# A change to a kernel

A Trainium2 kernel in raw Bass. Each change is traced through the code before it is run; then its result is given, and at the end why.

## The inputs

From the reference program:

~~~python
kernel_name = 'mk_pixart_seq_d4_seqx_r4_d05e4d'
~~~

The reference program's inputs, by name, type and shape:

~~~text
x: float32 [2, 1024, 256]
ctx_1024: float32 [2, 64, 256]
cond_1024: float32 [2, 256]
L0_xcond_Wq: float32 [256, 256]
L0_xcond_bq: float32 [256]
L0_xcond_Wkv: float32 [256, 512]
L0_xcond_bkv: float32 [512]
L0_xcond_Wp: float32 [256, 256]
L0_xcond_bp: float32 [256]
L0_xcond_Wss_q: float32 [256, 512]
L0_xcond_bss_q: float32 [512]
L0_xcond_Wss_kv: float32 [256, 512]
L0_xcond_bss_kv: float32 [512]
L1_xcond_ln_gamma: float32 [256]
L1_xcond_ln_beta: float32 [256]
L1_xcond_Wq: float32 [256, 256]
L1_xcond_Wk: float32 [256, 256]
L1_xcond_Wv: float32 [256, 256]
L1_xcond_router_W: float32 [768, 3]
L1_xcond_router_b: float32 [3]
L1_xcond_e_w1: float32 [3, 768, 512]
L1_xcond_e_b1: float32 [3, 512]
L1_xcond_e_w2: float32 [3, 512, 256]
L1_xcond_e_b2: float32 [3, 256]
L1_xcond_gate_w1: float32 [768, 256]
L1_xcond_gate_b1: float32 [256]
L1_xcond_gate_w2: float32 [256, 256]
L1_xcond_gate_b2: float32 [256]
L1_xcond_out_w: float32 [256, 256]
L1_xcond_out_b: float32 [256]
L2_xcond_W_mod: float32 [256, 1536]
L2_xcond_b_mod: float32 [1536]
L2_xcond_W_qkv: float32 [256, 768]
L2_xcond_b_qkv: float32 [768]
L2_xcond_W_proj: float32 [256, 256]
L2_xcond_b_proj: float32 [256]
L2_xcond_W_qc: float32 [256, 256]
L2_xcond_b_qc: float32 [256]
L2_xcond_W_kvc: float32 [256, 512]
L2_xcond_b_kvc: float32 [512]
L2_xcond_W_cproj: float32 [256, 256]
L2_xcond_b_cproj: float32 [256]
L2_xcond_W_mlp1: float32 [256, 1024]
L2_xcond_b_mlp1: float32 [1024]
L2_xcond_W_mlp2: float32 [1024, 256]
L2_xcond_b_mlp2: float32 [256]
L3_xcond_w_ada: float32 [256, 2304]
L3_xcond_b_ada: float32 [2304]
L3_xcond_w_qkv: float32 [256, 768]
L3_xcond_b_qkv: float32 [768]
L3_xcond_w_so: float32 [256, 256]
L3_xcond_b_so: float32 [256]
L3_xcond_w_q: float32 [256, 256]
L3_xcond_b_q: float32 [256]
L3_xcond_w_kv: float32 [256, 512]
L3_xcond_b_kv: float32 [512]
L3_xcond_w_co: float32 [256, 256]
L3_xcond_b_co: float32 [256]
L3_xcond_w_m1: float32 [256, 2048]
L3_xcond_b_m1: float32 [2048]
L3_xcond_w_m2: float32 [1024, 256]
L3_xcond_b_m2: float32 [256]
~~~

## The kernel

This version passes the check below. Parts that the changes do not touch are left out, as marked.

~~~python
from contextlib import ExitStack
import numpy as np
import concourse.bass as bass
import concourse.mybir as mybir
F32 = mybir.dt.float32
F32R = mybir.dt.float32r
ALU = mybir.AluOpType
ACT = mybir.ActivationFunctionType
X = mybir.AxisListType.X
P = 128
D = 256
KC = D // P
B = 2
# ... lines 14 to 21 left out
S = 64
SHIFT = 64
E = 3
RH = 512
MC = E * RH // P
# ... lines 27 to 37 left out
N_MOD = 38
# ... lines 39 to 41 left out
M_HB = 48
N_MC = 62
# ... lines 44 to 46 left out
C_COND = 118
N_COL = 122
# ... lines 49 to 57 left out
def build(nc, out, g):
    es = ExitStack()
    with es:
        base = (nc.sbuf_base + 63) // 64 * 64
        top = [base]
        def at(name, shape, dt, offset):
            return nc.alloc_sbuf_tensor_at(name, shape, dt, offset=offset)
        def keep(name, shape, dt=F32):
            size = int(np.prod(shape[1:])) * 4
            o = top[0]
            top[0] = o + (size + 31) // 32 * 32
            return at(name, shape, dt, o)
        def region(size):
            o = top[0]
            top[0] += size
            return o
        def sem(name):
            return es.enter_context(nc.semaphore(name))
        ident = keep("ident", [P, P])
# ... lines 77 to 82 left out
        sel3 = keep("sel3", [E, E, P])
        b2 = keep("b2", [E, D])
        vb2 = keep("vb2", [P, D])
        vb3 = keep("vb3", [P, D])
        rb = keep("rb", [P, E])
        colT = keep("colT", [P, N_COL])
        mod2 = keep("mod2", [P, B, N_MC])
        kT2 = keep("kT2", [P, 3, KC, B, S])
        v_ctx2 = keep("v_ctx2", [P, B, 3, HC, 32])
        kw2 = keep("kw2", [P, KC, B, S])
        N_VW = E * RH + D + E
        vw2 = keep("vw2", [S, B, N_VW])
        rc2 = keep("rc2", [P, B, E])
        mod = keep("mod", [P, N_MC])
        v_ctx = keep("v_ctx", [P, 3, HC, 32])
        kw = keep("kw", [P, KC, S])
        kT = keep("kT", [P, 3, KC, S])
# ... lines 100 to 105 stand in the diff
        ve = keep("ve", [P, NB, TB])
        rstd = keep("rstd", [P, NB, TB])
        mx = keep("mx", [P, 2, H])
        mm = keep("mm", [P, 2, T])
        mh = keep("mh", [P, 2, T], F32R)
        fr = keep("fr", [P, 2, TB, 4])
        r1m = keep("r1m", [P, NB, TB])
        lg = keep("lg", [P, NB, TB, E])
        rm = keep("rm", [P, NB, TB])
        RA = region(40 * 1024 + 64)
        RC1 = region(34 * 1024)
        RC2 = region(24 * 1024)
        RF = region(48 * 1024)
        assert top[0] <= nc.sbuf_usable_end, (top[0], nc.sbuf_usable_end)
        K1 = 1024
        def weights(start, items):
            made, o = [], start
            for name, shape in items:
                made.append(at(name, shape, F32, o))
                o += (int(np.prod(shape[1:])) * 4 + 31) // 32 * 32
            return made, o
        (wq0, wp0, w1, wg1, wr, w2, wg2, wout, wv2, wqk2), e0 = weights(RA, [
            ("wq0", [P, KC, D]), ("wp0", [P, KC, D]), ("w1", [P, E, KC, RH]), ("wg1", [P, KC, D]),
            ("wr", [P, KC, E]), ("w2", [P, MC, D]), ("wg2", [P, KC, D]), ("wout", [P, KC, D]),
            ("wv2", [P, KC, D]), ("wqk2", [P, KC, 2 * D])])
        assert e0 <= RC1
        (wproj, wqc, wcp, wm1, wm2, wqkv3, wso, wq3, wco), e1 = weights(RC1, [
            ("wproj", [P, KC, D]), ("wqc", [P, KC, D]), ("wcp", [P, KC, D]), ("wm1", [P, KC, HID]),
            ("wm2", [P, NC_HID, D]), ("wqkv3", [P, KC, 3 * D]), ("wso", [P, KC, D]), ("wq3", [P, KC, D]),
            ("wco", [P, KC, D])])
        assert e1 <= RC2
# ... lines 137 to 150 stand in the diff
        yT = at("yT", [P, NB, KC, BLK], F32, RF)
        qT = at("qT", [P, NB, KC, BLK], F32, RF + 8 * K1)
        oT = at("oT", [P, NB, KC, BLK], F32, RF + 8 * K1)
        ring = at("ring", [P, 4, BLK], F32, RF + 16 * K1)
        kblk = at("kblk", [P, KC, HC, S], F32, RF + 16 * K1)
        rs = at("rs", [P, BLK], F32, RF + 20 * K1)
        m8 = at("m8", [P, 2, H, TOPK], F32, RF + 22 * K1)
        prob = at("prob", [P, 2, 1024], F32, RF + 24 * K1)
        probT = at("probT", [P, 2, HC, P], F32, RF + 32 * K1)
        vx = at("vx", [P, HC, 64], F32, RF + 40 * K1)
        o_tok = at("o_tok", [P, 2, D], F32, RF + 42 * K1)
        wprobT = at("wprobT", [P, 2, HC, P], F32, RF + 32 * K1)
        wkblk = at("wkblk", [P, 2, HC, P], F32, RF + 40 * K1)
        vw = at("vw", [S, N_VW], F32, RC2)
        p1T = at("p1T", [S, NB, BLK], F32, RC2 + 8 * K1)
        gT = at("gT", [P, NB, KC, BLK], F32, RC2 + 12 * K1)
        g1 = [at("g1_0", [P, KC, BLK], F32, RC2 + 20 * K1), at("g1_1", [P, KC, BLK], F32, RF + 44 * K1)]
        p1 = at("p1", [P, NB, TB, S], F32, RF + 24 * K1)
        pT = at("pT", [E, NB, BLK], F32, RF + 26 * K1)
        p_bc = at("p_bc", [P, NB, E, BLK], F32, RF + 32 * K1)
        rT = [at("rT_0", [P, KC, BLK], F32, RF + 44 * K1), at("rT_1", [P, KC, BLK], F32, RC2 + 20 * K1)]
        qx = at("qx", [P, 4, L], F32R, RA)
        kx = at("kx", [P, 4, L], F32R, RA + 16 * K1)
        dense = [at(n, [P, L], F32R, o) for n, o in (("q_hi", RC2 + 8 * K1), ("q_lo", RA + 32 * K1),
                                                     ("k_hi", RC2), ("k_lo", RC2 + 4 * K1))]
        v2 = at("v2", [P, T, H * VS + HD], F32, RC2 + 12 * K1)
        pt = at("pt", [P, 8, L], F32, RF + 16 * K1)
        accS = at("accS", [P, 2, BLK], F32, RF + 8 * K1)
        mt = at("mt", [P, T, P], F32, RF + 12 * K1)
        gate3 = [at("gate3_0", [P, 4, BLK], F32, RA), at("gate3_1", [P, 4, BLK], F32, RF + 16 * K1)]
        up3 = [at("up3_0", [P, 4, BLK], F32, RA + 8 * K1), at("up3_1", [P, 4, BLK], F32, RF + 24 * K1)]
        taken = at("taken", [P, 2, H * S], F32, RA + 16 * K1)
        prob3 = at("prob3", [P, 3, H * S], F32, RA + 24 * K1)
# ... lines 184 to 194 stand in the diff
        ln_turned, hT_ready = sem("ln_turned"), sem("hT_ready")
        q_done, qT_ready = sem("q_done"), sem("qT_ready")
        kblk_ready, s_ready, s_read, p_exp, p_turned, pT_ready = (sem(n) for n in (
            "kblk_ready", "s_ready", "s_read", "p_exp", "p_turned", "pT_ready"))
        ts_ready, ts_read, top_marked, top_sub, top_exp, top_ready, tp_turned, tpT_ready, tpv_done, to_ready, to_turned, toT_ready = (sem(n) for n in (
            "ts_ready", "ts_read", "top_marked", "top_sub", "top_exp", "top_ready", "tp_turned", "tpT_ready", "tpv_done", "to_ready", "to_turned", "toT_ready"))
        pv_done, o_ready, o_turned, oT_ready = sem("pv_done"), sem("o_ready"), sem("o_turned"), sem("oT_ready")
        y_done, yT_ready, y_turned, x_final = sem("y_done"), sem("yT_ready"), sem("y_turned"), sem("x_final")
        p1s_done, p1_sub, p1_exp, p1_ready, p1_turned, p1T_ready = (sem(n) for n in (
            "p1s_done", "p1_sub", "p1_exp", "p1_ready", "p1_turned", "p1T_ready"))
        lg_done, lg_sub, lg_exp, lg_ready, lg_turned, pT_made = (sem(n) for n in (
            "lg_done", "lg_sub", "lg_exp", "lg_ready", "lg_turned", "pT_made"))
        g1_done, g1_ready, g2_done, gT_ready, pbc_done, pbc_ready = (sem(n) for n in (
            "g1_done", "g1_ready", "g2_done", "gT_ready", "pbc_done", "pbc_ready"))
        mt_clear, ot_turned, passed = sem("mt_clear"), sem("ot_turned"), sem("passed")
        h1_done, h1_act, h1_ready, w2_done, rT_ready = (sem(n) for n in (
            "h1_done", "h1_act", "h1_ready", "w2_done", "rT_ready"))
        h2_done, h2_ready, w22_done = sem("h2_done"), sem("h2_ready"), sem("w22_done")
        h3_done, h3_read, h3_ready, w32_done = sem("h3_done"), sem("h3_read"), sem("h3_ready"), sem("w32_done")
        v_done, v_ready, v2_clear = sem("v_done"), sem("v_ready"), sem("v2_clear")
        ring_ready, ring_read, spread_read, hi_ready = (sem(n) for n in ("ring_ready", "ring_read", "spread_read", "hi_ready"))
        st_ready, pt_ready, pv2_done, acc_read, mt_ready = (sem(n) for n in (
            "st_ready", "pt_ready", "pv2_done", "acc_read", "mt_ready"))
        qk3_done, qk3_ready, v3_done, v3_ready, v3_clear = (sem(n) for n in (
            "qk3_done", "qk3_ready", "v3_done", "v3_ready", "v3_clear"))
        wk_ready, ws_ready, ws_read, wp_exp, wp_turned, wpT_ready, wpv_done, wo_ready = (sem(n) for n in (
            "wk_ready", "ws_ready", "ws_read", "wp_exp", "wp_turned", "wpT_ready", "wpv_done", "wo_ready"))
# ... lines 222 to 238 stand in the diff
                n = a.shape[0] // P
                if name in ("L0_xcond_bkv", "L2_xcond_b_kvc", "L3_xcond_b_kv"):
# ... lines 241 to 249 stand in the diff
            sp.dma_start(s_sel[:, :, :, :], g["c_sel"]).then_inc(consts_ld, 16)
            sp.dma_start(k_aug[:, :], g["c_k_aug"]).then_inc(consts_ld, 16)
            sp.dma_start(sel3[:, :, :], g["c_sel3"]).then_inc(consts_ld, 16)
            for tile, name, a, z in ((vb2, "L2_xcond_b_qkv", 2 * D, 3 * D), (vb3, "L3_xcond_b_qkv", 2 * D, 3 * D),
                                     (rb, "L1_xcond_router_b", 0, E)):
                sp.dma_start(tile[:, :], g[name][a:z].unsqueeze(0).broadcast_to([P, z - a])).then_inc(consts_ld, 16)
            for i, name in enumerate(("L0_xcond_bkv", "L2_xcond_b_kvc", "L3_xcond_b_kv")):
                sp.dma_start(s_vb[:, i, :], g[name][D:2 * D].unsqueeze(0).broadcast_to([P, D])).then_inc(consts_ld, 16)
            sp.dma_start(b2[:, :], g["L1_xcond_e_b2"]).then_inc(consts_ld, 16)
            def load_ra():
                for tile, name in ((wq0, "L0_xcond_Wq"), (wp0, "L0_xcond_Wp"), (wg2, "L1_xcond_gate_w2"),
                                   (wout, "L1_xcond_out_w")):
                    sp.dma_start(tile[:, :, :], rows(g[name])).then_inc(ra_ld, 16)
                sp.dma_start(wqk2[:, :, :], rows(g["L2_xcond_W_qkv"][:, 0:2 * D])).then_inc(ra_ld, 16)
                sp.dma_start(wv2[:, :, :], rows(g["L2_xcond_W_qkv"][:, 2 * D:3 * D])).then_inc(ra_ld, 16)
                for e in range(E):
                    sp.dma_start(w1[:, e, :, :], rows(g["L1_xcond_e_w1"][e, 0:D, :])).then_inc(ra_ld, 16)
                sp.dma_start(wg1[:, :, :], rows(g["L1_xcond_gate_w1"][0:D, :])).then_inc(ra_ld, 16)
                sp.dma_start(wr[:, :, :], rows(g["L1_xcond_router_W"][0:D, :])).then_inc(ra_ld, 16)
                sp.dma_start(w2[:, :, :], g["L1_xcond_e_w2"].rearrange("e (k p) n -> p (e k) n", p=P)).then_inc(ra_ld, 16)
            load_ra()
            sp.sem_inc(out_stored, 1)
            with sp.Fori(0, B) as b:
                xb = g["x"][b, :, :]
                sp.wait_ge(out_stored, b * 64 + 1)
                sp.dma_start(x[:, 0:TB, :], xb[SHIFT:SHIFT + BLK, :].rearrange("(t p) d -> p t d", p=P)).then_inc(x_ld[0], 16)
                sp.dma_start(x[:, TB:T - 1, :], xb[SHIFT + BLK:L - SHIFT, :].rearrange("(t p) d -> p t d", p=P)).then_inc(x_ld[1], 16)
                sp.dma_start(x[0:SHIFT, T - 1, :], xb[L - SHIFT:L, :]).then_inc(x_ld[1], 16)
                sp.dma_start(x[SHIFT:P, T - 1, :], xb[0:SHIFT, :]).then_inc(x_ld[1], 16)
                sp.wait_ge(ring_read, b * N_SCORE + N_SCORE)
                sp.wait_ge(pv2_done, b * T * NP + T * NP)
                sp.dma_start(w3a[:, :, :], rows(g["L3_xcond_w_m1"])).then_inc(rc2_ld, 16)
                sp.dma_start(w3b[:, :, :], rows(g["L3_xcond_w_m2"])).then_inc(rc2_ld, 16)
                sp.wait_ge(w32_done, b * NB * NC_HID + NC_HID)
                load_ra()
                ob = out[b, :, :]
                sp.wait_ge(x_final, b * NB + 1)
                sp.dma_start(ob[SHIFT:SHIFT + BLK, :].rearrange("(t p) d -> p t d", p=P), x[:, 0:TB, :]).then_inc(out_stored, 16)
                sp.wait_ge(x_final, b * NB + 2)
                sp.dma_start(ob[SHIFT + BLK:L - SHIFT, :].rearrange("(t p) d -> p t d", p=P), x[:, TB:T - 1, :]).then_inc(out_stored, 16)
                sp.dma_start(ob[L - SHIFT:L, :], x[0:SHIFT, T - 1, :]).then_inc(out_stored, 16)
                sp.dma_start(ob[0:SHIFT, :], x[SHIFT:P, T - 1, :]).then_inc(out_stored, 16)
            sp.wait_ge(out_stored, B * 64 + 1)
            sp.wait_ge(ra_ld, (B + 1) * N_RA)
        @block.tensor
        def _(pe):
# ... lines 296 to 298 left out
                                    start=c == 0, stop=c == KC - 1)
                return ins
            def turn_block(k, src, bank=None):
                bank = 4 * k if bank is None else bank
                for c in range(KC):
# ... lines 304 to 310 stand in the diff
            for v in range(3):
# ... lines 312 to 345 stand in the diff
                    ins = pe.matmul(ps[:, bank, slot * P:(slot + 1) * P], w[:, c, m * P:(m + 1) * P], s_ctxT[:, v, c, :, 0, :],
                                    start=c == 0, stop=c == KC - 1)
                return ins
            for m in range(KC):
                key(0, m, s_kv0, m, 0)
                key(0, KC + m, s_kvc, m, 1)
                key(1, m, s_kv3, m, 2)
                key(1, KC + m, s_k1, m, 2)
                ins = key(2, m, s_v1, m, 2)
            ins.then_inc(set_pe, 1)
            pe.wait_ge(set_dve, 4)
            for i, (bank, w) in enumerate(((3, s_kv0), (6, s_kvc), (7, s_kv3))):
                for b in range(B):
                    for c in range(KC):
                        ins = pe.matmul(ps[:, bank, b * D:(b + 1) * D], s_ctxT[:, i, c, b, :, :].rearrange("p a s -> p (a s)"),
                                        w[:, c, D:2 * D], start=c == 0, stop=c == KC - 1)
            ins.then_inc(set_pe, 1)
            pe.wait_ge(set_dve, 5)
            for i in range(KC):
                for j in range(KC):
                    ins = pe.matmul(ps[:, 0, i * P:(i + 1) * P], s_wqT[:, j, i * P:(i + 1) * P], s_k1T[:, j, :], start=j == 0, stop=j == KC - 1)
            for b in range(B):
                for c in range(KC):
                    lhsT = s_vT[:, c, b * S:(b + 1) * S]
                    st_, sp_ = c == 0, c == KC - 1
                    pe.matmul(ps[0:S, 0, D + b * 4:D + b * 4 + E], lhsT, s_rev[:, c, :], start=st_, stop=sp_)
            for b in range(B):
                for c in range(KC):
                    lhsT = s_vT[:, c, b * S:(b + 1) * S]
                    pe.matmul(ps[0:S, 1, b * D:(b + 1) * D], lhsT, s_gev[:, c, :], start=c == 0, stop=c == KC - 1)
            pe.wait_ge(set_dve, 6)
            for b in range(B):
                for e in range(E):
                    for c in range(KC):
                        lhsT = s_vT[:, c, b * S:(b + 1) * S]
# ... lines 381 to 387 stand in the diff
                    turn_block(k, xhat, bank).then_inc(ln_turned, 1)
                def query(i, k, ln_i, w):
                    pe.wait_ge(hT_ready, b * (2 * N_LN + 2) + ln_i + k + 1)
                    linear(4 * k + 2, w, 0, hT[:, k])
                    linear(4 * k + 3, w, 1, hT[:, k]).then_inc(q_done, 1)
                def residual(i, k, turn, w=None, o_wait=None, src=oT, bank=None):
# ... lines 394 to 398 left out
                    else:
                        bank = 4 * k if bank is None else bank
                        pe.wait_ge(yT_ready, b * 2 * N_RES + 2 * i + k + 1)
                        for t in range(TB):
                            for c in range(KC):
                                ins = pe.transpose(ps[:, bank + t // 2, t % 2 * D + c * P:t % 2 * D + (c + 1) * P],
                                                   yT[:, k, c, t * P:(t + 1) * P], ident[:, :])
                        ins.then_inc(y_turned, 1)
                def context_attention(i):
# ... lines 408 to 419 left out
                    def turn(t):
# ... lines 421 to 423 left out
                        for j in range(HC):
                            ins = pe.transpose(ps[:, 4 + j // 4, j % 4 * P:(j % 4 + 1) * P], prob[:, t % 2, j * P:(j + 1) * P], ident[:, :])
# ... lines 426 to 435 left out
                    def turn_outputs(t):
# ... lines 437 to 439 left out
                        for c in range(KC):
                            ins = pe.transpose(ps[:, 7, t % 2 * D + c * P:t % 2 * D + (c + 1) * P], o_tok[:, t % 2, c * P:(c + 1) * P], ident[:, :])
# ... lines 442 to 548 left out
                def take(sem, n):
# ... lines 550 to 553 left out
                    read_by[place] = sem, n
# ... lines 555 to 605 left out
                def finish(p):
                    bank = take_dve()
                    pe.wait_ge(acc_read, b * NP + p + 1)
                    for j in range(TB):
                        ins = pe.transpose(ps[:, bank, j * P:(j + 1) * P], accS[:, p % 2, j * P:(j + 1) * P], ident[:, :])
# ... lines 611 to 641 left out
                        second = uses[1]
                    if u == 5 and p >= 1:
                        finish(p - 1)
                weigh_values(T * NP - 1)
                finish(NP - 1)
                assert uses == [N_RING, N_SCORE]
# ... lines 648 to 653 stand in the diff
                    residual(2, k, True)
                for k in range(NB):
                    ln(3, k)
                for k in range(NB):
                    query(1, k, 8, wqc)
                context_attention(1)
# ... lines 660 to 849 left out
                        residual(7, 0, True, bank=6)
                    if n >= NC_HID + 2:
                        down(n - 2)
                residual(7, 1, True, bank=0)
        @block.scalar
# ... lines 855 to 875 stand in the diff
                    ins = act.activation(s_crep[:, c, bb, :], colT[:, col:col + 1].broadcast_to([P, P]), ACT.Copy)
            ins.then_inc(set_act, 1)
            act.wait_ge(set_pe, 2)
            for v in (1, 2):
                for c in range(KC):
# ... lines 881 to 886 stand in the diff
                    act.activation(vw2[:, bb, e * RH:(e + 1) * RH], ps[0:S, 2 + bb * E + e, :], ACT.Copy)
                act.activation(vw2[:, bb, MC * P:MC * P + D], ps[0:S, 1, bb * D:(bb + 1) * D], ACT.Copy)
            act.wait_ge(set_dve, 7)
            for bb in range(B):
                ins = act.activation(vw2[:, bb, MC * P + D:MC * P + D + E], ps[0:S, 0, D + bb * 4:D + bb * 4 + E], ACT.Copy)
            ins.then_inc(set_act, 1)
            act.wait_ge(set_pe, 8)
            act.wait_ge(set_act, 4)
            act.wait_ge(set_dve, 7)
            for tile, name in ((wproj, "L2_xcond_W_proj"), (wqc, "L2_xcond_W_qc"), (wcp, "L2_xcond_W_cproj"),
                               (wm1, "L2_xcond_W_mlp1"), (wm2, "L2_xcond_W_mlp2"), (wqkv3, "L3_xcond_w_qkv"),
                               (wso, "L3_xcond_w_so"), (wq3, "L3_xcond_w_q"), (wco, "L3_xcond_w_co")):
                act.dma_start(tile[:, :, :], rows(g[name])).then_inc(rc1_ld, 16)
            with act.Fori(0, B) as b:
                act.wait_ge(begun, b + 1)
                def ln(i, k, cols, bank=None):
                    bank = 4 * k if bank is None else bank
                    act.wait_ge(ln_turned, b * 2 * N_LN + 2 * i + k + 1)
                    for c in range(KC):
                        if cols is None:
                            ins = act.activation(hT[:, k, c, :], ps[:, bank + c, :], ACT.Copy)
# ... lines 908 to 911 left out
                def query(i, k, col):
                    act.wait_ge(q_done, b * 2 * N_Q + 2 * i + k + 1)
                    for c in range(KC):
                        ins = affine(qT[:, k, c, :], ps[:, 4 * k + 2 + c, :], 1.0, colT[:, col + c:col + c + 1])
# ... lines 916 to 921 left out
                def context_attention(i):
# ... lines 923 to 926 left out
                    def copy(t):
# ... lines 928 to 930 left out
                        act.activation(probT[:, t % 2, :, :], ps[:, 4:6, :].rearrange("p a (j q) -> p (a j) q", q=P), ACT.Copy).then_inc(pT_ready, 1)
                    def outputs(t):
                        act.wait_ge(o_turned, u0 + t + 1)
                        act.activation(oT[:, t // TB, :, t % TB * P:(t % TB + 1) * P], ps[:, 7, t % 2 * D:(t % 2 + 1) * D].rearrange("p (c q) -> p c q", c=KC),
                                       ACT.Copy).then_inc(oT_ready, 1)
# ... lines 936 to 956 left out
                for k in range(NB):
                    act.wait_ge(p1_turned, b * NB + k + 1)
                    act.activation(p1T[:, k, :], ps[0:S, 4 * k, :], ACT.Copy).then_inc(p1T_ready, 1)
# ... lines 960 to 967 left out
                for k in range(NB):
                    act.wait_ge(lg_turned, b * NB + k + 1)
                    act.activation(pT[:, k, :], ps[0:E, 4 * k + 3, :], ACT.Copy).then_inc(pT_made, 1)
# ... lines 971 to 981 left out
                def routed(k):
                    act.wait_ge(w2_done, n0 + k * MC + MC)
# ... lines 984 to 986 left out
                for n in range(NB * MC):
# ... lines 988 to 991 left out
                    act.activation(ring[:, n % 4, :], ps[:, n % 4, :], ACT.Silu, bias=mod[:, M_HB + m:M_HB + m + 1]).then_inc(h1_act, 1)
# ... lines 993 to 1004 left out
                def high_parts(c, qk):
                    col = (C_BQ2, C_BK2)[qk] + c
                    affine(dense[2 * qk][:, :], place(), 1.0, colT[:, col:col + 1]).then_inc(hi_ready, 1)
                def spread(p, qk):
                    if qk == 0:
                        act.activation(qx[:, p % 4, :], place(), ACT.Copy).then_inc(spread_read, 1)
# ... lines 1011 to 1019 left out
                def outputs(p):
# ... lines 1021 to 1023 left out
                    act.activation(accS[:, p % 2, :], ps[:, 7, :], ACT.Copy).then_inc(acc_read, 1)
# ... lines 1025 to 1070 left out
                for n in range(NB * NC_HID):
# ... lines 1072 to 1075 left out
                    act.activation(ring[:, n % 4, :], ps[:, n % 4, :], ACT.Gelu_apprx_tanh, bias=colT[:, C_BM1 + m:C_BM1 + m + 1]).then_inc(h2_ready, 1)
# ... lines 1077 to 1092 left out
                def window_copy(u):
# ... lines 1094 to 1096 left out
                    act.activation(wprobT[:, u % 2, :, :], ps[:, 4:6, :].rearrange("p a (j q) -> p (a j) q", q=P), ACT.Copy).then_inc(wpT_ready, 1)
# ... lines 1098 to 1113 left out
                def top_copy(t):
# ... lines 1115 to 1117 left out
                    act.activation(prob3[:, t % 3, :], ps[:, 0:2, :].rearrange("p a n -> p (a n)"), ACT.Copy).then_inc(ts_read, 1)
# ... lines 1119 to 1121 left out
                def turned(t):
                    for half in range(2):
# ... lines 1124 to 1126 left out
                        act.activation(probT[:, t % 2, 4 * half:4 * half + 4, :], ps[:, 2 + half, :].rearrange("p (j q) -> p j q", q=P), ACT.Copy).then_inc(tpT_ready, 1)
                def outputs3(t):
                    act.wait_ge(to_turned, t0 + t + 1)
                    act.activation(oT[:, t // TB, :, t % TB * P:(t % TB + 1) * P], ps[:, 2, 0:D].rearrange("p (c q) -> p c q", c=KC), ACT.Copy).then_inc(toT_ready, 1)
# ... lines 1131 to 1133 left out
                def hidden(n):
# ... lines 1135 to 1141 left out
                    affine(up3[k][:, m % 4, :], ps[:, 5, :], 1.0, colT[:, col:col + 1]).then_inc(h3_read, 1)
# ... lines 1143 to 1187 left out
        @block.vector
        def _(dve):
            steps = [0]
            def link(ins):
                steps[0] += 1
                ins.then_inc(dve_step, 1)
                dve.wait_ge(dve_step, steps[0])
            dve.wait_ge(ctx_ld, 16)
            link(dve.bn_stats(s_st[:, 0:6], s_ctx[:, :]))
            link(dve.bn_aggr(s_st[:, 6:8], s_st[:, 0:6]))
            dve.tensor_scalar(s_st[:, 8:9], s_st[:, 7:8], EPS5, None, ALU.add)
            dve.tensor_scalar(s_st[:, 9:10], s_st[:, 7:8], EPS6, None, ALU.add).then_inc(ctx_var, 1)
            dve.wait_ge(ctx_rstd, 1)
            for v in range(2):
                dve.tensor_scalar(s_xh[:, v, :], s_ctx[:, :], s_st[:, 6:7], s_st[:, 10 + v:11 + v], ALU.subtract, ALU.mult)
# ... lines 1203 to 1215 stand in the diff
                o = M_BG + KC * i
                ins = dve.tensor_tensor(mod2[:, :, o:o + KC], mod2[:, :, m:m + KC],
                                        colT[:, o:o + KC].unsqueeze(1).broadcast_to([P, B, KC]), ALU.mult)
            link(ins)
            dve.wait_ge(set_pe, 2)
            for c in range(KC):
                for b in range(B):
                    for dup in range(2):
                        ins = dve.tensor_scalar(s_ctxT[:, 0, c, b, dup, :], ps[:, 1, c * P + b * S:c * P + (b + 1) * S],
# ... lines 1225 to 1234 stand in the diff
            for m in range(KC):
                for i, (bank, slot, col) in enumerate(((0, m, C_BK0), (0, KC + m, C_BKC), (1, m, C_BK3C))):
                    dve.tensor_scalar(kT2[:, i, m, :, :], ps[:, bank, slot * P:(slot + 1) * P].rearrange("p (b s) -> p b s", b=B),
                                      colT[:, col + m:col + m + 1], None, ALU.add)
                dve.tensor_copy(s_k1T[:, m, :], ps[:, 1, (KC + m) * P:(KC + m + 1) * P])
                ins = dve.tensor_copy(s_vT[:, m, :], ps[:, 2, m * P:(m + 1) * P])
            ins.then_inc(set_dve, 1)
            dve.wait_ge(set_pe, 7)
            for i, bank in enumerate((3, 6, 7)):
                for b in range(B):
                    for odd in range(2):
                        r = slice(S * odd, S * odd + S)
                        ins = dve.tensor_tensor(v_ctx2[r, b, i, :, HD * odd:HD * odd + HD],
                                                ps[r, bank, b * D:(b + 1) * D].rearrange("p (j c) -> p j c", c=2 * HD)[:, :, HD * odd:HD * odd + HD],
                                                s_vb[r, i, :].rearrange("p (j c) -> p j c", c=2 * HD)[:, :, HD * odd:HD * odd + HD], ALU.add)
            ins.then_inc(set_dve, 1)
            dve.wait_ge(set_pe, 8)
            dve.tensor_copy(kw2[:, :, :, :].rearrange("p i b s -> p i (b s)"), ps[:, 0, 0:KC * P].rearrange("p (i n) -> p i n", i=KC)).then_inc(set_dve, 1)
            dve.wait_ge(set_dve, 7)
            dve.wait_ge(set_act, 4)
            dve.wait_ge(dve_step, steps[0])
            with dve.Fori(0, B) as b:
                dve.sem_clear(dve_step)
                steps[0] = 0
                dve.tensor_copy(mod[:, :], mod2[:, b, :])
# ... lines 1260 to 1262 left out
                dve.tensor_copy(rc[:, :], rc2[:, b, :])
                dve.tensor_copy(vw[:, :], vw2[:, b, :]).then_inc(begun, 1)
                dve.wait_ge(begun, b + 1)
                def statistics(i, k):
                    for t in range(TB):
                        ins = dve.bn_stats(st[:, k, t, :], x[:, TB * k + t, :])
                    link(ins)
                    for t in range(TB):
                        ins = dve.bn_aggr(mv[:, k, t, :], st[:, k, t, :])
                    link(ins)
                    dve.tensor_scalar(ve[:, k, :], mv[:, k, :, 1], EPS5 if i < 2 else EPS6, None, ALU.add).then_inc(ve_ready, 1)
# ... lines 1274 to 1278 left out
                def residual(i, k, bank=None):
                    bank = 4 * k if bank is None else bank
                    dve.wait_ge(y_turned, b * 2 * N_RES + 2 * i + k + 1)
                    return dve.tensor_tensor(x[:, TB * k:TB * (k + 1), :].rearrange("p t d -> p (t d)"),
                                             x[:, TB * k:TB * (k + 1), :].rearrange("p t d -> p (t d)"),
                                             ps[:, bank:bank + 2, :].rearrange("p a n -> p (a n)"), ALU.add)
                def residual_norm(i):
                    link(residual(i, 0))
# ... lines 1287 to 1291 left out
                def build_keys(i):
# ... lines 1293 to 1296 left out
                    dve.tensor_copy(vx[:, :, 2 * HD:], ones_ctx[:, :].unsqueeze(1).broadcast_to([P, HC, 64 - 2 * HD])).then_inc(kblk_ready, 1)
                def outputs(t, bank, u0, done, turned, ready):
# ... lines 1299 to 1304 left out
                    dve.tensor_tensor(o_tok[:, t % 2, :].rearrange("p (j a d) -> p j a d", j=HC, a=2), o[:, :, 0:2 * HD].rearrange("p j (a d) -> p j a d", a=2),
                                      r.unsqueeze(3).broadcast_to([P, HC, 2, HD]), ALU.mult).then_inc(ready, 1)
                def context_attention(i):
# ... lines 1308 to 1310 left out
                    def centre(t):
# ... lines 1312 to 1315 left out
                        dve.tensor_tensor(prob[:, t % 2, :].rearrange("p (h s) -> p h s", s=S), heads(t),
                                          mx[:, t % 2, :].unsqueeze(2).broadcast_to([P, H, S]), ALU.subtract).then_inc(s_read, 1)
# ... lines 1318 to 1335 left out
                for k in range(NB):
# ... lines 1337 to 1339 left out
                    dve.tensor_tensor(p1[:, k, :, :], sc, r1m[:, k, :].unsqueeze(2).broadcast_to([P, TB, S]), ALU.subtract).then_inc(p1_sub, 1)
                for k in range(NB):
# ... lines 1342 to 1344 left out
                    dve.tensor_tensor(p1[:, k, :, :], p1[:, k, :, :], r1m[:, k, :].unsqueeze(2).broadcast_to([P, TB, S]), ALU.mult).then_inc(p1_ready, 1)
                for k in range(NB):
# ... lines 1347 to 1350 left out
                    dve.tensor_tensor(lg[:, k, :, :], lg[:, k, :, :], rm[:, k, :].unsqueeze(2).broadcast_to([P, TB, E]), ALU.subtract).then_inc(lg_sub, 1)
                for k in range(NB):
# ... lines 1353 to 1355 left out
                    dve.tensor_tensor(lg[:, k, :, :], lg[:, k, :, :], rm[:, k, :].unsqueeze(2).broadcast_to([P, TB, E]), ALU.mult).then_inc(lg_ready, 1)
                dve.wait_ge(pbc_ready, b * NB + NB)
                n0 = b * NB * MC
                for n in range(NB * MC):
                    dve.wait_ge(h1_act, n0 + n + 1)
                    dve.tensor_tensor(ring[:, n % 4, :], ring[:, n % 4, :], p_bc[:, n // MC, n % MC // 4, :], ALU.mult).then_inc(h1_ready, 1)
# ... lines 1362 to 1381 left out
                def low_parts(c, qk):
                    dve.wait_ge(hi_ready, b * 2 * KC + 2 * c + qk + 1)
                    col = (C_BQ2, C_BK2)[qk] + c
                    dve.scalar_tensor_tensor(dense[2 * qk + 1][:, :], place(), colT[:, col:col + 1], dense[2 * qk][:, :].bitcast(F32),
                                             ALU.add, ALU.subtract).then_inc(ring_read, 1)
# ... lines 1387 to 1396 left out
                def add_maxima(p):
                    dve.tensor_tensor(qx[:, p % 4, :], place(), qx[:, p % 4, :].bitcast(F32), ALU.add).then_inc(ring_read, 1)
# ... lines 1399 to 1449 left out
                def window_centre(u):
# ... lines 1451 to 1455 left out
                    dve.tensor_tensor(prob[:, u % 2, :].rearrange("p (h s) -> p h s", s=P), sc,
                                      mx[:, u % 2, 0:HC].unsqueeze(2).broadcast_to([P, HC, P]), ALU.subtract).then_inc(ws_read, 1)
# ... lines 1458 to 1511 left out
                def add(k, bank):
# ... lines 1513 to 1534 left out
                add(0, 6)
# ... lines 1536 to 1559 left out
                add(1, 2)
                times(7)
                normalise(7, 1)
                for n in range(NC_HID, 2 * NC_HID):
                    times(n)
                    if n == NC_HID + 1:
                        residual(7, 0, 6).then_inc(x_final, 1)
                residual(7, 1, 0).then_inc(x_final, 1)
# ... lines 1568 to 1573 stand in the diff
            pool.tensor_tensor(s_st[:, 10:12], s_st[:, 8:10], minus_half[:, 0:2], ALU.pow).then_inc(ctx_rstd, 1)
            with pool.Fori(0, B) as b:
                def ln(i, blocks=range(NB)):
                    for k in blocks:
                        pool.wait_ge(ve_ready, b * 2 * N_LN + 2 * i + k + 1)
                        pool.tensor_tensor(rstd[:, k, :], ve[:, k, :], minus_half[:, :], ALU.pow).then_inc(rstd_ready, 1)
# ... lines 1580 to 1598 left out
                for u in range(N_UNIT):
# ... lines 1600 to 1604 left out
                    pool.tensor_tensor(wkblk[:, u % 2, :, :], kT3[:, t // TB, c, t % TB * P:(t % TB + 1) * P].unsqueeze(1).broadcast_to([P, HC, P]),
                                       head_mask[:, :].unsqueeze(2).broadcast_to([P, HC, P]), ALU.mult).then_inc(wk_ready, 1)
                ln(6)
                t0 = b * T
                def centre(t):
                    pool.wait_ge(top_marked, t0 + t + 1)
                    sc = prob3[:, t % 3, :].rearrange("p (h s) -> p h s", s=S)
                    pool.tensor_tensor(sc, sc, m8[:, t % 2, :, 0].unsqueeze(2).broadcast_to([P, H, S]), ALU.subtract).then_inc(top_sub, 1)
# ... lines 1613 to 1652 left out
~~~

## The check

Each version is built for the chip and then run in the instruction-level simulator with its race detector on. The run must end, and the outputs must be finite and agree with the reference within bounds. A version can fail by a data race, a semaphore race, a deadlock, NaN or inf, wrong values, a read of memory that it has not written, or a refusal by the build. The simulator fills memory that was never written with NaN and refuses most reads of bytes that still belong to an earlier tile. The race detector takes semaphore waits and drains, with what follows from them, as order. Queue order serves between TensorE's matmuls and transposes, except in the row-tile case below; on another engine it does not order a compute instruction's write after an earlier compute instruction's read, whatever the distance. It also counts as data races, when nothing orders them, two engines on one PSUM bank and 32-partition quadrant, reads included; two matmuls from different row tiles of one tiling mode into one bank and quadrant; and two Pool instructions in which different Q7 cores both read or both write the same 16 partitions, the cores being counted from each operand's start partition. A wait on an engine's compute instruction covers its earlier compute instructions. Most reads of SBUF or PSUM bytes last written under another tensor's name are refused, padding included.

## Change 1, to the kernel above

~~~diff
--- before.py
+++ after.py
@@ -100,6 +100,7 @@
         rc = keep("rc", [P, E])
         x = keep("x", [P, T, D])
         s_sel = at("s_sel", [P, 4, 4, P], F32, top[0])
+        s_mrow = at("s_mrow", [P, 4, 512], F32, top[0] + 8 * 1024)
         hT = keep("hT", [P, NB, KC, BLK])
         st = keep("st", [P, NB, TB, 6])
         mv = keep("mv", [P, NB, TB, 2])
@@ -137,14 +138,14 @@
         (w3a, w3b), e2 = weights(RC2, [("w3a", [P, KC, 2 * HID]), ("w3b", [P, NC_HID, D])])
         assert e2 <= RF
         (s_ss_q, s_ss_kv, s_mod, s_ada, s_kv0, s_q1, s_k1, s_v1, s_ev, s_an, s_gev, s_gan, s_rev, s_ran, s_kvc, s_kv3,
-         s_rows, s_ctx, s_xh, s_ctxT, s_k1T, s_wqT, s_vT, s_crep, s_vb, s_silu, s_st), e3 = weights(RC1, [
+         s_rows, s_ctx, s_xh, s_ctxT, s_k1T, s_wqT, s_vT, s_crep, s_vb, s_silu, s_cond, s_st), e3 = weights(RC1, [
              ("s_ss_q", [P, KC, 2 * D]), ("s_ss_kv", [P, KC, 2 * D]), ("s_mod", [P, KC, 6 * D]),
              ("s_ada", [P, KC, 9 * D]), ("s_kv0", [P, KC, 2 * D]), ("s_q1", [P, KC, D]), ("s_k1", [P, KC, D]),
              ("s_v1", [P, KC, D]), ("s_ev", [P, E, KC, RH]), ("s_an", [P, E, KC, RH]), ("s_gev", [P, KC, D]),
              ("s_gan", [P, KC, D]), ("s_rev", [P, KC, E]), ("s_ran", [P, KC, E]), ("s_kvc", [P, KC, 2 * D]),
              ("s_kv3", [P, KC, 2 * D]), ("s_rows", [P, P]), ("s_ctx", [P, D]), ("s_xh", [P, 3, D]),
              ("s_ctxT", [P, 3, KC, B, 2, S]), ("s_k1T", [P, KC, B * S]), ("s_wqT", [P, KC, D]),
-             ("s_vT", [P, KC, B * S]), ("s_crep", [P, KC, B, P]), ("s_vb", [P, 3, D]), ("s_silu", [P, B * KC]),
+             ("s_vT", [P, KC, B * S]), ("s_crep", [P, KC, B, P]), ("s_vb", [P, 3, D]), ("s_silu", [P, KC, 32]), ("s_cond", [P, KC, 32]),
              ("s_st", [P, 16])])
         assert e3 <= top[0], (e3, top[0])
         xhat = at("xhat", [P, T, D], F32, RF)
@@ -184,11 +185,12 @@
         v3 = at("v3", [P, T, H, 32], F32, RA)
         kT3 = at("kT3", [P, NB, KC, BLK], F32, RA + 16 * K1)
         ps = es.enter_context(nc.psum_tensor("ps", [P, 8, 512], F32))
-        consts_ld, rows_ld, ctx_ld = sem("consts_ld"), sem("rows_ld"), sem("ctx_ld")
+        consts_ld, ident_ld, rows_ld, ctx_ld = sem("consts_ld"), sem("ident_ld"), sem("rows_ld"), sem("ctx_ld")
         s_mod_ld, s_kv_ld, s_l1_ld, rc1_ld = sem("s_mod_ld"), sem("s_kv_ld"), sem("s_l1_ld"), sem("rc1_ld")
         ra_ld, rc2_ld, out_stored = sem("ra_ld"), sem("rc2_ld"), sem("out_stored")
         x_ld = [sem("x_ld0"), sem("x_ld1")]
         set_pe, set_act, set_dve, set_pool = sem("set_pe"), sem("set_act"), sem("set_dve"), sem("set_pool")
+        mrow_done, mrow_copied = sem("mrow_done"), sem("mrow_copied")
         dve_step, ctx_var, ctx_rstd = sem("dve_step"), sem("ctx_var"), sem("ctx_rstd")
         begun = sem("begun")
         ve_ready, rstd_ready, xhat_ready = sem("ve_ready"), sem("rstd_ready"), sem("xhat_ready")
@@ -222,17 +224,15 @@
         block = es.enter_context(nc.Block())
         def rows(a):
             return a.rearrange("(k p) n -> p k n", p=P)
-        @block.sync
-        def _(sp):
-            sp.dma_start(s_ctx[:, :], g["ctx_1024"].rearrange("b s d -> (b s) d")).then_inc(ctx_ld, 16)
-            sp.dma_start(ident[:, :], g["c_ident"]).then_inc(consts_ld, 16)
+        vectors = ("L0_xcond_bss_q", "L0_xcond_bss_kv", "L2_xcond_b_mod", "L3_xcond_b_ada", "L2_xcond_b_proj",
+                   "L2_xcond_b_mlp2", "L3_xcond_b_so", "L3_xcond_b_co", "L3_xcond_b_m2", "L1_xcond_e_b1",
+                   "L1_xcond_gate_b1", "L0_xcond_bq", "L0_xcond_bp", "L0_xcond_bkv", "L1_xcond_ln_gamma",
+                   "L1_xcond_ln_beta", "L1_xcond_gate_b2", "L1_xcond_out_b", "L2_xcond_b_qkv", "L2_xcond_b_qc",
+                   "L2_xcond_b_kvc", "L2_xcond_b_cproj", "L2_xcond_b_mlp1", "L3_xcond_b_qkv", "L3_xcond_b_q",
+                   "L3_xcond_b_kv", "L3_xcond_b_m1", "cond_1024")
+        def load_rows(eng, first, last):
             r = 0
-            for name in ("L0_xcond_bss_q", "L0_xcond_bss_kv", "L2_xcond_b_mod", "L3_xcond_b_ada", "L2_xcond_b_proj",
-                         "L2_xcond_b_mlp2", "L3_xcond_b_so", "L3_xcond_b_co", "L3_xcond_b_m2", "L1_xcond_e_b1",
-                         "L1_xcond_gate_b1", "L0_xcond_bq", "L0_xcond_bp", "L0_xcond_bkv", "L1_xcond_ln_gamma",
-                         "L1_xcond_ln_beta", "L1_xcond_gate_b2", "L1_xcond_out_b", "L2_xcond_b_qkv", "L2_xcond_b_qc",
-                         "L2_xcond_b_kvc", "L2_xcond_b_cproj", "L2_xcond_b_mlp1", "L3_xcond_b_qkv", "L3_xcond_b_q",
-                         "L3_xcond_b_kv", "L3_xcond_b_m1", "cond_1024"):
+            for i, name in enumerate(vectors):
                 a = g[name]
                 if len(a.shape) == 2:
                     a = a.rearrange("e n -> (e n)")
@@ -241,9 +241,23 @@
                     n = KC
                 if name in ("L2_xcond_b_qkv", "L3_xcond_b_qkv"):
                     n = 2 * KC
-                sp.dma_start(s_rows[r:r + n, :], a[0:n * P].rearrange("(n p) -> n p", p=P)).then_inc(rows_ld, 16)
+                if first <= i < last:
+                    eng.dma_start(s_rows[r:r + n, :], a[0:n * P].rearrange("(n p) -> n p", p=P)).then_inc(rows_ld, 16)
                 r += n
             assert r == N_COL
+        @block.sync
+        def _(sp):
+            sp.dma_start(s_ctx[:, :], g["ctx_1024"].rearrange("b s d -> (b s) d")).then_inc(ctx_ld, 16)
+            sp.dma_start(ident[:, :], g["c_ident"]).then_inc(ident_ld, 16)
+            load_rows(sp, 0, 16)
+            for tile, name in ((s_q1, "L1_xcond_Wq"), (s_k1, "L1_xcond_Wk"), (s_v1, "L1_xcond_Wv")):
+                sp.dma_start(tile[:, :, :], rows(g[name])).then_inc(s_l1_ld, 16)
+            for e in range(E):
+                sp.dma_start(s_ev[:, e, :, :], rows(g["L1_xcond_e_w1"][e, D:2 * D, :])).then_inc(s_l1_ld, 16)
+                sp.dma_start(s_an[:, e, :, :], rows(g["L1_xcond_e_w1"][e, 2 * D:3 * D, :])).then_inc(s_l1_ld, 16)
+            for tile, name, part in ((s_gev, "L1_xcond_gate_w1", 1), (s_gan, "L1_xcond_gate_w1", 2),
+                                     (s_rev, "L1_xcond_router_W", 1), (s_ran, "L1_xcond_router_W", 2)):
+                sp.dma_start(tile[:, :, :], rows(g[name][part * D:(part + 1) * D, :])).then_inc(s_l1_ld, 16)
             sp.dma_start(head_mask[:, :], g["c_head_mask"]).then_inc(consts_ld, 16)
             sp.dma_start(ones_ctx[:, :], g["c_ones_ctx"]).then_inc(consts_ld, 16)
             sp.dma_start(ones_win[:, :, :], g["c_ones_win"]).then_inc(consts_ld, 16)
@@ -304,7 +318,7 @@
                     for t in range(TB):
                         ins = pe.transpose(ps[:, bank + c, t * P:(t + 1) * P], src[:, TB * k + t, c * P:(c + 1) * P], ident[:, :])
                 return ins
-            pe.wait_ge(consts_ld, 14 * 16)
+            pe.wait_ge(ident_ld, 16)
             pe.wait_ge(rows_ld, 28 * 16)
             pe.transpose(ps[:, 0, 0:N_COL], s_rows[0:N_COL, :], ident[0:N_COL, 0:N_COL]).then_inc(set_pe, 1)
             pe.wait_ge(set_dve, 1)
@@ -312,34 +326,42 @@
                 for c in range(KC):
                     ins = pe.transpose(ps[:, 1 + v, c * P:(c + 1) * P], s_xh[:, v, c * P:(c + 1) * P], ident[:, :])
             ins.then_inc(set_pe, 1)
+            def as_rows(bank, w512, cond):
+                for c in range(KC):
+                    for i, w in enumerate(w512):
+                        ins = pe.matmul(ps[32 * i:32 * i + 32, bank, 0:w.shape[2]], cond[:, c, :], w[:, c, :], start=c == 0, stop=c == KC - 1)
+                ins.then_inc(mrow_done, 1)
+            def as_columns(bank, r, w512):
+                for q in range(4):
+                    n = 32 * sum(w.shape[2] > P * q for w in w512)
+                    ins = pe.transpose(ps[:, bank, q * P:q * P + n], s_mrow[0:n, r, q * P:(q + 1) * P], ident[0:n, 0:n])
+                return ins
             pe.wait_ge(s_mod_ld, 4 * 16)
             pe.wait_ge(set_act, 1)
-            silu = s_silu[:, :].rearrange("p (b c) -> p c b", c=KC)
-            n = 0
-            for w, chunks in ((s_ss_q, 4), (s_ss_kv, 4), (s_mod, 12), (s_ada, 18)):
-                for m in range(chunks):
-                    for c in range(KC):
-                        ins = pe.matmul(ps[:, 4, n * B:(n + 1) * B], w[:, c, m * P:(m + 1) * P], silu[:, c, :],
-                                        start=c == 0, stop=c == KC - 1)
-                    n += 1
+            lots = [w[:, :, o:min(o + 512, w.shape[2])] for w in (s_ss_q, s_ss_kv, s_mod, s_ada) for o in range(0, w.shape[2], 512)]
+            lots = [lots[0:4], lots[4:8], lots[8:]]
+            for r in range(3):
+                as_rows(4 + r, lots[r], s_silu)
+            for r in range(3):
+                pe.wait_ge(mrow_copied, r + 1)
+                ins = as_columns(4 + r, r, lots[r])
             ins.then_inc(set_pe, 1)
             pe.wait_ge(s_l1_ld, 13 * 16)
             pe.wait_ge(set_act, 2)
-            cond = colT[:, C_COND:C_COND + B * KC].rearrange("p (b c) -> p c b", c=KC)
-            for m in range(MC + KC):
-                for c in range(KC):
-                    w = s_an[:, m // 4, c, m % 4 * P:(m % 4 + 1) * P] if m < MC else s_gan[:, c, (m - MC) * P:(m - MC + 1) * P]
-                    ins = pe.matmul(ps[:, 5, m * B:(m + 1) * B], w, cond[:, c, :], start=c == 0, stop=c == KC - 1)
+            anchor = [s_an[:, e] for e in range(E)] + [s_gan]
+            as_rows(7, anchor, s_cond)
+            pe.wait_ge(mrow_copied, 4)
+            as_columns(7, 3, anchor)
             for b in range(B):
                 for c in range(KC):
-                    ins = pe.matmul(ps[:, 5, 64 + b * 4:64 + b * 4 + E], s_crep[:, c, b, :], s_ran[:, c, :], start=c == 0, stop=c == KC - 1)
+                    ins = pe.matmul(ps[:, 7, 480 + b * 4:480 + b * 4 + E], s_crep[:, c, b, :], s_ran[:, c, :], start=c == 0, stop=c == KC - 1)
             ins.then_inc(set_pe, 1)
+            pe.wait_ge(set_dve, 3)
             for i in range(KC):
                 for j in range(KC):
                     ins = pe.transpose(ps[:, 6, (j * KC + i) * P:(j * KC + i + 1) * P], s_q1[:, i, j * P:(j + 1) * P], ident[:, :])
             ins.then_inc(set_pe, 1)
             pe.wait_ge(s_kv_ld, 3 * 16)
-            pe.wait_ge(set_dve, 3)
             pe.wait_ge(set_act, 3)
             def key(bank, slot, w, m, v):
                 for c in range(KC):
@@ -381,7 +403,6 @@
                         ins = pe.matmul(ps[0:S, 2 + b * E + e, :], lhsT, s_ev[:, e, c, :], start=c == 0, stop=c == KC - 1)
             ins.then_inc(set_pe, 1)
             pe.wait_ge(set_dve, 7)
-            pe.wait_ge(rc1_ld, 9 * 16)
             with pe.Fori(0, B) as b:
                 def ln(i, k, bank=None):
                     pe.wait_ge(xhat_ready, b * 2 * N_LN + 2 * i + k + 1)
@@ -648,6 +669,7 @@
                 for k in range(NB):
                     pe.wait_ge(ring_read, b * N_SCORE + N_SCORE)
                     turn_block(k, xhat).then_inc(ot_turned, 1)
+                pe.wait_ge(rc1_ld, 9 * 16)
                 for k in range(NB):
                     residual(2, k, False, wproj, (hT_ready, b * (2 * N_LN + 2) + 6 + k + 1), hT)
                 for k in range(NB):
@@ -855,21 +877,17 @@
         def _(act):
             def affine(dst, src, scale, bias):
                 return act.activation(dst, src, ACT.Identity, bias=bias, scale=scale)
+            load_rows(act, 16, len(vectors))
             for tile, name in ((s_ss_q, "L0_xcond_Wss_q"), (s_ss_kv, "L0_xcond_Wss_kv"), (s_mod, "L2_xcond_W_mod"),
                                (s_ada, "L3_xcond_w_ada")):
                 act.dma_start(tile[:, :, :], rows(g[name])).then_inc(s_mod_ld, 16)
             for tile, name in ((s_kv0, "L0_xcond_Wkv"), (s_kvc, "L2_xcond_W_kvc"), (s_kv3, "L3_xcond_w_kv")):
                 act.dma_start(tile[:, :, :], rows(g[name])).then_inc(s_kv_ld, 16)
-            for tile, name in ((s_q1, "L1_xcond_Wq"), (s_k1, "L1_xcond_Wk"), (s_v1, "L1_xcond_Wv")):
-                act.dma_start(tile[:, :, :], rows(g[name])).then_inc(s_l1_ld, 16)
-            for e in range(E):
-                act.dma_start(s_ev[:, e, :, :], rows(g["L1_xcond_e_w1"][e, D:2 * D, :])).then_inc(s_l1_ld, 16)
-                act.dma_start(s_an[:, e, :, :], rows(g["L1_xcond_e_w1"][e, 2 * D:3 * D, :])).then_inc(s_l1_ld, 16)
-            for tile, name, part in ((s_gev, "L1_xcond_gate_w1", 1), (s_gan, "L1_xcond_gate_w1", 2),
-                                     (s_rev, "L1_xcond_router_W", 1), (s_ran, "L1_xcond_router_W", 2)):
-                act.dma_start(tile[:, :, :], rows(g[name][part * D:(part + 1) * D, :])).then_inc(s_l1_ld, 16)
             act.wait_ge(set_dve, 2)
-            act.activation(s_silu[:, :], colT[:, C_COND:C_COND + B * KC], ACT.Silu).then_inc(set_act, 1)
+            act.wait_ge(set_pool, 1)
+            cond = colT[:, C_COND:C_COND + B * KC].rearrange("p (b c) -> p c b", c=KC)
+            act.activation(s_silu[:, :, 0:B], cond, ACT.Silu).then_inc(set_act, 1)
+            act.activation(s_cond[:, :, 0:B], cond, ACT.Copy)
             for bb in range(B):
                 for c in range(KC):
                     col = C_COND + bb * KC + c
@@ -881,6 +899,11 @@
                     for dup in range(2):
                         ins = act.activation(s_ctxT[:, v, c, :, dup, :], ps[:, 1 + v, c * P:(c + 1) * P].rearrange("p (b s) -> p b s", b=B), ACT.Copy)
             ins.then_inc(set_act, 1)
+            for r, parts in enumerate((((P, 0, 512),), ((P, 0, 512),), ((64, 0, 256), (32, 256, 512)), ((P, 0, 256), (96, 256, 512)))):
+                act.wait_ge(mrow_done, r + 1)
+                for n, o, z in parts:
+                    ins = act.activation(s_mrow[0:n, r, o:z], ps[0:n, 4 + r, o:z], ACT.Copy)
+                ins.then_inc(mrow_copied, 1)
             act.wait_ge(set_pe, 8)
             for bb in range(B):
                 for e in range(E):
@@ -1203,13 +1226,21 @@
             dve.tensor_copy(s_xh[:, 2, :], s_ctx[:, :]).then_inc(set_dve, 1)
             dve.wait_ge(set_pe, 1)
             dve.tensor_copy(colT[:, :], ps[:, 0, 0:N_COL]).then_inc(set_dve, 1)
-            dve.wait_ge(consts_ld, 14 * 16)
+            dve.wait_ge(consts_ld, 13 * 16)
             dve.tensor_copy(sel[:, :, :, :], s_sel[:, :, :, :])
             link(dve.memset(v_ctx2[:, :, :, :, :], 0.0))
             dve.wait_ge(set_dve, 2)
             dve.wait_ge(set_pe, 3)
-            link(dve.tensor_tensor(mod2[:, :, 0:N_MOD], ps[:, 4, 0:N_MOD * B].rearrange("p (n b) -> p b n", b=B),
-                                   colT[:, 0:N_MOD].unsqueeze(1).broadcast_to([P, B, N_MOD]), ALU.add))
+            def plus_biases(first, bank, lot, lots, chunks):
+                n = lots * chunks
+                rows = ps[:, bank, :].rearrange("p (q i s) -> p s i q", q=4, i=4)
+                return dve.tensor_tensor(mod2[:, :, first:first + n].rearrange("p b (i q) -> p b i q", q=chunks),
+                                         rows[:, 0:B, lot:lot + lots, 0:chunks],
+                                         colT[:, first:first + n].rearrange("p (i q) -> p i q", q=chunks).unsqueeze(1).broadcast_to([P, B, lots, chunks]), ALU.add)
+            plus_biases(0, 4, 0, 4, 4)
+            plus_biases(16, 5, 0, 4, 4)
+            plus_biases(32, 6, 0, 1, 4)
+            link(plus_biases(36, 6, 1, 1, 2))
             for m in SCALES:
                 ins = dve.tensor_scalar(mod2[:, :, m:m + KC], mod2[:, :, m:m + KC], 1.0, None, ALU.add)
             for i, m in enumerate(GATED):
@@ -1225,10 +1256,10 @@
                                                 mod2[:, b, M_SC_KV + c:M_SC_KV + c + 1], mod2[:, b, M_SH_KV + c:M_SH_KV + c + 1], ALU.mult, ALU.add)
             ins.then_inc(set_dve, 1)
             dve.wait_ge(set_pe, 4)
-            dve.tensor_tensor(mod2[:, :, M_HB:N_MC], ps[:, 5, 0:(N_MC - M_HB) * B].rearrange("p (n b) -> p b n", b=B),
-                              colT[:, M_HB:N_MC].unsqueeze(1).broadcast_to([P, B, N_MC - M_HB]), ALU.add)
+            plus_biases(M_HB, 7, 0, E, RH // P)
+            plus_biases(M_HB + MC, 7, E, 1, KC)
             for b in range(B):
-                dve.tensor_tensor(rc2[:, b, :], ps[:, 5, 64 + 4 * b:64 + 4 * b + E], rb[:, :], ALU.add)
+                dve.tensor_tensor(rc2[:, b, :], ps[:, 7, 480 + 4 * b:480 + 4 * b + E], rb[:, :], ALU.add)
             dve.wait_ge(set_pe, 5)
             dve.tensor_copy(s_wqT[:, :, :].rearrange("p j i -> p (j i)"), ps[:, 6, :]).then_inc(set_dve, 1)
             dve.wait_ge(set_pe, 6)
@@ -1568,6 +1599,8 @@
                 dve.wait_ge(x_final, b * NB + NB)
         @block.gpsimd
         def _(pool):
+            pool.memset(s_silu[:, :, :], 0.0)
+            pool.memset(s_cond[:, :, :], 0.0)
             pool.memset(minus_half[:, :], -0.5).then_inc(set_pool, 1)
             pool.wait_ge(set_pool, 1)
             pool.wait_ge(ctx_var, 1)
~~~

### Trace

1. The diff in order.
- A new tensor `s_mrow` [P,4,512] sits at `top[0] + 8 * 1024`, before `hT` is kept.
- In the RC1 setup area, `s_silu` grows to [P,KC,32] and `s_cond` is new.
- New semaphores are `ident_ld`, `mrow_done` and `mrow_copied`.
- The row loads become `load_rows`, split 0..16 on SP and 16..28 on ScalarE. The ident DMA moves to `ident_ld`, and 13 L1 loads move from ScalarE to SP.
- PE waits `ident_ld` instead of `consts_ld`. `as_rows` and `as_columns` use banks 4 to 7, the `set_dve` 3 wait comes earlier, and the router matmul moves to bank 7.
- PE's `rc1_ld` wait moves down to just before `residual(2)`.
- ScalarE waits `set_pool`, writes `s_silu` and `s_cond`, and copies PSUM rows to `s_mrow`.
- DVE waits 13 * 16 and builds `mod2` with `plus_biases`. Pool zeroes `s_silu` and `s_cond`.

2. Does the row count still reach 28 * 16? `vectors` has 28 names: SP issues indices 0 to 15 (16 DMAs), ScalarE 16 to 27 (12 DMAs). The running `r` advances for every name on both calls, so destinations are disjoint and end at `N_COL`. The PE wait is for the full sum.

3. Constants: removing ident leaves 13 increments on `consts_ld`, and DVE waits 13 * 16. PE no longer waits on it directly, but `pe.wait_ge(set_dve, 3)` follows a DVE increment placed after that wait. The order for `sel3` and `b2` is therefore carried through DVE before the loop.

4. Does the setup area fit? In bytes:
- `s_ss_q` to `s_ada`: 4096+4096+12288+18432 = 38912.
- `s_kv0`: 43008. Then `s_q1`, `s_k1`, `s_v1`: 49152.
- `s_ev`, `s_an`: 73728. `s_gev`, `s_gan`: 77824. `s_rev`, `s_ran`: 77888.
- `s_kvc`, `s_kv3`: 86080. `s_rows`, `s_ctx`, `s_xh`: 90688.
- `s_ctxT`: 96832. `s_k1T`, `s_wqT`, `s_vT`: 100928.
- `s_crep`, `s_vb`: 106048. `s_silu`, `s_cond`, `s_st`: 106624.

RC1 to the end is 34+24+48 KiB = 108544, so `assert e3 <= top[0]` holds.

5. Padding columns: Pool's two memsets come before `minus_half ... then_inc(set_pool, 1)`, and ScalarE waits `set_pool` 1 before writing columns 0:B. A wait on a compute instruction covers the engine's earlier compute instructions. PE reads `s_silu` after `set_act` 1 and `s_cond` after `set_act` 2, which comes after the `s_cond` copy. All 32 columns are written and ordered.

6. `as_rows`: widths are 512, 512, three of 512, then 512 four times and 256, ten in all, split 4, 4, 2. Output partitions are 32i..32i+32, with M=32. Each i has its own quadrant, so `start` at c=0 clears only that quadrant, as the Trainium skill's PSUM page describes the zero region. The interleaved groups keep their sums.

7. `as_columns`: for r=2, n is 64 at q=0,1 and 32 at q=2,3. The copies write (64, 0..256) and (32, 256..512), so nothing unwritten is read. For r=3, n is 128, 128, 96, 96, and the copies are P and 96. Transposes overwrite bank 4+r only after `mrow_copied` r+1, hence after ScalarE has read it. The last trip writes columns 384..480 of bank 7, and the router takes 480..488, so they are disjoint.

8. DVE side: the bank view is (q 4, i 4, s 32), so column q*128+i*32+s matches the transposes. `plus_biases(32, 6, 0, 1, 4)` and `(36, 6, 1, 1, 2)` cover indices 32 to 37, so `N_MOD` 38 is complete. `(48, 7, 0, 3, 4)` and `(60, 7, 3, 1, 2)` end at 62. DVE reads bank 6 before `set_dve` 3, and PE now waits for that before its `s_q1` transposes into bank 6. Each instruction has one PSUM input. No cycle appears: `set_dve` 3 needs `set_pe` 3, which needs only ScalarE's copies.

9. Whose bytes lie under `s_mrow`? At `s_sel`, `top[0]` = A. `s_sel` covers A..A+8192 and `s_mrow` covers A+8192..A+16384. The keeps that follow are `hT` (2*2*512*4 = 8192), ending at A+8192, then the small ones. `NB*BLK` is 1024, from the 8 KiB spacing of `yT` and `qT`. `H*S` is 1024, from `prob3` filled by two banks, so H=16.
- `st` 192, `mv` 64, `ve` 32, `rstd` 32, `mx` 128, `mm` 64, `mh` 64, `fr` 128, `r1m` 32, `lg` 96, `rm` 32. The sum is 864.

So RA starts at A+8192+864, and `s_mrow` reaches 7328 bytes into RA. Its row 0 (2048 bytes) covers the small tiles and the first 1184 bytes of RA. Rows 1 to 3 lie wholly in RA.

10. What uses RA during setup? `weights(RA, ...)` puts `wq0` at RA..+2048, `wp0` at +2048..+4096 and `w1` from +4096. SP issues `load_ra()` right after its constant loads, before `sp.Fori`. The printed SP code from `s_ctx` down to that call holds no `wait_ge` at all. These DMAs write all 128 partitions of `wq0`, `wp0` and `w1`.

11. Is there an order with `s_mrow`? ScalarE writes it after `mrow_done` r+1, which rests on `s_mod_ld`, `set_act`, `set_dve` and `set_pool`. PE reads it after `mrow_copied`. None of these follows `ra_ld`, and SP waits on neither `mrow_copied` nor `set_pe`. Both directions are open: the `wq0` DMA may land before, between or after ScalarE's row 0 write and PE's transpose. The L1 loads now ahead of it on SP change timing only, and the Trainium skill says a completion semaphore, not a queue, gives DMA order.

12. What would the values do? If the weights land first, `s_mrow` destroys part of `wq0`, `wp0` and `w1`. If they land between copy and transpose, PE would read bytes written under another name. Either follows from the same missing order, and the write-write pair of ScalarE and DMA is unordered on every schedule.

13. The moved `rc1_ld` wait: PE's first printed use of these tiles is `wproj` in `residual(2)`, directly after the new wait. The earlier loop lines are left out. On ScalarE the load still follows `set_pe` 8, so PE's reads of `s_ss_q` and `s_ada` are over.

14. Weighing: banks, counts, padding and setup space close. The certain fault is the overlap of `s_mrow` with RA, whose early loads nothing orders against ScalarE's copies or PE's transposes. The forecast is a data race report, with a refused read under another name as the less likely first message.

Verdict before the run: it fails with a data race (chance of passing: 4 in 100).

### Result

The version failed with a data race.

~~~text
RaceCondition: Single-core race (core 0)
WRITE(s_mrow_75) without proper synchronization with prior op WRITE(wq0_88) that updates ra_ld to 16, but this WRITE only waited on ra_ld >= 0. The prior op is SDMA packets on HWDGE queue of SP (qSPDynamicHW) engines 0,1,2,3,4,5,6,7,8,9,10,11,12,13,14,15 (#44 on engine 0).
Prior Instruction I-226 :  SP DMACopy out=[dt.float32@wq0_88_set:[[512, 128], [256, 2], [1, 256]]] in=[dt.float32@in_L0_xcond_Wq_dram_set:[[256, 128], [32768, 2], [1, 256]]] queue=qSPDynamicHW mode=Copy oob_is_err=True cce_op=AluOpType.bypass single_packet=False ant_dge_precooked=True  update:S[ra_ld]+=16
Current Instruction I-5099 : ACT Activation wait:S[mrow_done]>=1 out=[dt.float32@s_mrow_75_set:[[2048, 128], [1, 512]]] in=[dt.float32@ps_set+2048:[[4096, 128], [1, 512]], 0, 1, 0] func=ActivationFunctionType.Copy  update:S[mrow_copied]++1
~~~

## Trying a fix

Step 11 found it: the message pairs ScalarE's first `s_mrow` copy (I-5099, waiting `mrow_done` 1) with SP's `wq0` DMA (I-226, `ra_ld` to 16), with `ra_ld` >= 0 awaited. `s_mrow` needs bytes idle until PE's transposes end; `vw2`'s are, and `load_ra()` stays early.

~~~diff
--- before.py
+++ after.py
@@ -92,4 +92,5 @@
         kw2 = keep("kw2", [P, KC, B, S])
         N_VW = E * RH + D + E
+        s_mrow = at("s_mrow", [P, 4, 512], F32, top[0])
         vw2 = keep("vw2", [S, B, N_VW])
         rc2 = keep("rc2", [P, B, E])
@@ -101,5 +102,4 @@
         x = keep("x", [P, T, D])
         s_sel = at("s_sel", [P, 4, 4, P], F32, top[0])
-        s_mrow = at("s_mrow", [P, 4, 512], F32, top[0] + 8 * 1024)
         hT = keep("hT", [P, NB, KC, BLK])
         st = keep("st", [P, NB, TB, 6])
~~~

`vw2` holds 2 * 1795 * 4 = 14360 bytes per partition, so the 8192 of `s_mrow` fit and no total grows. ScalarE writes `vw2` only after `set_pe` 8, past PE's transposes and, through `mrow_copied`, its own copies; the three printed writes cover every column that DVE reads. The risks are an early `vw2` use on a left-out line and a second fault in the new transposes or moved waits. Both look small. Chance of passing: 83 in 100.

The patched version passed the check.

The pass confirms that `s_mrow` over `vw2`'s bytes is ordered in the simulator; the patched version was not run on a chip. The patch cures the fault by moving the rows to idle bytes. It adds no wait, keeps `load_ra()` early and gives up no part of the change. The forecast's doubts about left-out `vw2` uses, the new transposes and the moved waits brought no report.

## Why change 1 failed

The deciding rule is that when an engine and a DMA access the same bytes and at least one of them writes, semaphore waits or drains, with what follows from them, must order the two accesses, directly or through other engines. It comes from the check, and the Trainium skill's DMA page agrees that only the completion semaphore shows that data has landed. Before the change, `s_sel` ended exactly where `hT` ends, below RA, and no `s_mrow` existed.

A chip would be exposed too: late copies overwrite weights, and a late DMA overwrites rows (not run).

The trace in hindsight. Steps 9 to 11 decided it, and their byte sums and missing wait recount correctly. Step 8 is false where it says `set_pe` 3 "needs only ScalarE's copies": PE also waits `s_mod_ld` 4 * 16 and `set_act` 1, and ScalarE first needs `set_dve` 2 and `set_pool` 1. The absence of a cycle still holds in the printed lines. The read of step 12 would come from the same overlap, and the patched version lacks it. That version keeps the semaphore counts, padding, bank use and moved `rc1_ld` wait, so its pass settles those doubts for the simulator. Steps 8 and 13 cross left-out lines.

To carry over. When a scratch tensor is placed at a hand-computed offset over later allocations, add up where it ends in bytes and check every tile it reaches, including weights that an unwaited DMA preloads there.
